# A change to a kernel

A Trainium2 kernel in raw Bass. Each change is traced through the code before it is run; then its result is given, and at the end why.

## The inputs

The reference program's inputs, by name, type and shape:

~~~text
L0_attn_x: float32 [4, 2048, 256]
L0_attn_qkv_w: float32 [256, 768]
L0_attn_qkv_b: float32 [768]
L0_attn_out_w: float32 [256, 256]
L0_attn_out_b: float32 [256]
L0_ffn_gate_w: float32 [16, 256]
L0_ffn_gate_bias: float32 [16]
L0_ffn_w1: float32 [16, 192, 256]
L0_ffn_w2: float32 [16, 256, 192]
L0_ffn_w3: float32 [16, 192, 256]
L0_ffn_ws1: float32 [192, 256]
L0_ffn_ws2: float32 [256, 192]
L0_ffn_ws3: float32 [192, 256]
L0_c: float32 [4, 256]
L0_wmod: float32 [256, 1536]
~~~

## The kernel

This version passes the check below. Parts that the changes do not touch are left out, as marked.

~~~python
from contextlib import ExitStack
import numpy as np
# ... lines 3 to 8 stand in the diff
AX = mybir.AxisListType
B, T, D, H, HD = 4, 2048, 256, 16, 16
N = B * T
# ... lines 12 to 17 stand in the diff
    ENGINES = ("sync", "tensor", "vector", "scalar", "gpsimd")
    def __init__(self, nc, ctx):
        self.nc, self.ctx = nc, ctx
        self.q = {e: [] for e in self.ENGINES}
        self.sem, self.count = {}, {}
    def add(self, engine, fn, after=(), mark=None, dma=False):
        if mark is not None:
            if mark not in self.sem:
                self.sem[mark] = self.ctx.enter_context(self.nc.semaphore(mark))
                self.count[mark] = 0
            self.count[mark] += 16 if dma else 1
        flat = [x for t in after if t is not None for x in ([t] if isinstance(t[0], str) else t)]
        self.q[engine].append((fn, tuple(flat), mark, 16 if dma else 1))
        return None if mark is None else (mark, self.count[mark])
# ... lines 32 to 35 left out
    def play(self, engine, eng):
        seen = {}
        for fn, after, mark, inc in self.q[engine]:
            for name, value in after:
                if seen.get(name, 0) < value:
                    eng.wait_ge(self.sem[name], value)
# ... lines 42 to 45 left out
            if mark is not None:
                ins.then_inc(self.sem[mark], inc)
class Arena:
    def __init__(self, nc, start):
        self.nc, self.at, self.n = nc, start, 0
    def __call__(self, name, shape, dt):
        size = int(np.prod(shape[1:])) * (2 if dt == BF16 else 4)
        size = (size + 31) // 32 * 32
# ... lines 54 to 79 stand in the diff
        ce = A("ce", [128, 2, 4], F32)
        cd = A("cd", [128, 2, 4], F32)
        cr = A("cr", [128, 2, 4], F32)
        sc = A("sc", [128, 2, 4], F32)
        scb = A("scb", [128, 2, 4, 128], F32)
# ... lines 85 to 90 stand in the diff
        bvB = A("bvB", [128, 2, 256], F32)
        rC = A("rC", [128, T], F32)
        rS = A("rS", [128, T], F32)
# ... lines 94 to 100 left out
        ta = A("ta", [128, 2, 512], F32)
# ... lines 102 to 106 left out
        def load(dst, src, mark):
            return Q.add("sync", lambda e: e.dma_start(dst, src), mark=mark, dma=True)
# ... lines 109 to 116 left out
        tx = {0: load_x(0), 1: load_x(1)}
# ... lines 118 to 136 left out
        Q.add("vector", lambda e: e.tensor_copy(ident[:, :], cons[:, 0, :]), mark="c_k")
        Q.add("vector", lambda e: e.tensor_copy(sel[:, :], cons[:, 1, :]), mark="c_k")
        Q.add("vector", lambda e: e.tensor_copy(identb[:, :], cons[:, 0, :]), mark="c_k")
        Q.add("vector", lambda e: e.tensor_copy(m1[:, :], cons[:, 2, :]), mark="c_k")
        Q.add("vector", lambda e: e.tensor_copy(m2[:, :], cons[:, 3, :]), mark="c_k")
# ... lines 142 to 157 stand in the diff
        for n, (kind, dst) in enumerate(((2, GA), (5, GB))):
            for b in range(4):
                bank = 3 + b if n == 0 else 3 + b
                for k in (0, 1):
                    t = Q.add("tensor", lambda e, n=n, k=k, b=b, kind=kind: e.matmul(
                        PB[:, 3 + b // 2 + 2 * n, 256 * (b % 2):256 * (b % 2) + 256], scb[:, k, b, :],
                        wm_s[:, k, kind * 256:kind * 256 + 256], start=k == 0, stop=k == 1),
                        after=[t_scb, t_mT], mark="m_gate")
            src = PB[:, 3 + 2 * n:5 + 2 * n, :].rearrange("p a (b d) -> p (a b) d", d=256)
# ... lines 167 to 171 left out
            t = Q.add("vector", lambda e, dst=dst: e.tensor_tensor(gneg[:, :, :], dst[:, :, :], gneg[:, :, :], ALU.max),
                      after=[t], mark="c_g")
            t = Q.add("vector", lambda e: e.tensor_scalar(gneg[:, :, :], gneg[:, :, :], 0.25, None, ALU.max),
                      after=[t], mark="c_g")
            t = Q.add("vector", lambda e, dst=dst: e.scalar_tensor_tensor(
# ... lines 177 to 182 stand in the diff
        hT_free = [None, None]
        r_free = [None, None]
        pe_free = None
# ... lines 186 to 189 left out
        for c in range(16):
# ... lines 191 to 205 left out
            for f in (0, 1):
                for i in range(4):
                    tt = Q.add("tensor", lambda e, i=i, f=f, s=s: e.transpose(
                        PB[:, f, 128 * i:128 * i + 128], xn[:, s, i, 128 * f:128 * f + 128], ident[:, :]),
                        after=[t, t_k, tp_free[f]], mark="tp")
                th = Q.add("scalar", lambda e, f=f, s=s, b=b: e.activation(
# ... lines 212 to 237 left out
            for z in (0, 1):
                lo, hi = 2 + 2 * z, 3 + 2 * z
# ... lines 240 to 250 left out
            t1 = Q.add("scalar", lambda e, s=s: e.activation(pt[:, s, 0], r[:, s], ACT.Copy), after=[t, pt_free[s]], mark="p_hi")
            t2 = Q.add("gpsimd", lambda e, s=s: e.tensor_tensor(pe_[:, :, :], r[:, s], pt[:, s, 0], ALU.subtract),
# ... lines 253 to 265 left out
        A.at = phase_start
# ... lines 267 to 388 left out
        def group(g):
# ... lines 390 to 396 left out
            def st(p, c, kt):
# ... lines 398 to 400 left out
                for jj in (0, 1):
# ... lines 402 to 405 left out
                    if diag:
                        tk = Q.add("tensor", lambda e, j=j: e.matmul(
# ... lines 408 to 414 left out
            def pv(c, kt, pair):
                ob_ = nchunk[0] % 2
                bank = 6 + ob_
                for j in range(4):
                    pb, te, o0, n = pair[j // 2]
                    h = 4 * gi + j
                    tk = Q.add("tensor", lambda e, j=j, pb=pb, o0=o0, n=n, h=h: e.matmul(
# ... lines 422 to 426 left out
                if kt == 4 * c + 3:
# ... lines 428 to 430 left out
                    def norm():
                        td = Q.add("tensor", lambda e: e.matmul(PB[:, bank, :], sel[:, :], osb[:, :], start=True, stop=True,
# ... lines 433 to 450 left out
            for i, (c, kt) in enumerate(steps):
                want = min(len(mu), -(-len(mu) * (i + 1) // 37))
                p0 = st(0, c, kt)
                half = (want - done) // 2
# ... lines 455 to 469 left out
            for x_ in pend:
                tk = pv(*x_)
# ... lines 472 to 477 left out
            if gi == 3:
                assert not proj
                proj.extend(proj_units(b))
        for g in range(16):
            group(g)
# ... lines 483 to 501 stand in the diff
        st6f = A("st6f", [128, 2, 6], F32)
        mvf = A("mvf", [128, 2, 2], F32)
# ... lines 504 to 675 stand in the diff
        def _(eng):
# ... lines 677 to 682 stand in the diff
            Q.play("vector", eng)
        @block.scalar
        def _(eng):
            Q.play("scalar", eng)
        @block.gpsimd
        def _(eng):
            Q.play("gpsimd", eng)
def tables():
    inv = (1.0 / (np.float32(10000.0) ** (np.arange(0, HD, 2, dtype=np.float32) / np.float32(HD)))).astype(np.float32)
    fr = np.arange(T, dtype=np.float32)[:, None] * inv[None, :]
    rope = np.concatenate([np.sin(fr.astype(np.float64)), np.cos(fr.astype(np.float64))], -1).astype(np.float32)
    s, c = rope[:, 0::2].T, rope[:, 1::2].T
    k = np.arange(128)
    cons = np.zeros((128, 4, 128), np.float32)
    cons[:, 0, :] = np.eye(128, dtype=np.float32)
# ... lines 698 to 704 stand in the diff
    from concourse.bass_utils import run_bass_kernel_spmd
    a = np.ascontiguousarray
    qkv_w, qkv_b = np.asarray(L0_attn_qkv_w), np.asarray(L0_attn_qkv_b)
    head = np.arange(H)[:, None] * HD
    cols = [(z * D + head + 2 * np.arange(8)[None, :] + o).reshape(-1) for z in (0, 1) for o in (0, 1)]
    wo = np.zeros((4, 4, 32, D), np.float32)
    wo[:, :, 0:HD, :] = np.asarray(L0_attn_out_w).reshape(4, 4, HD, D)
    w1 = np.concatenate([np.asarray(L0_ffn_w1), np.asarray(L0_ffn_ws1)[None]], 0)
# ... lines 713 to 719 stand in the diff
        "wv": a(qkv_w[:, 2 * D:]),
        "bqk": a(np.stack([qkv_b[c] for c in cols], 1)),
        "bv": a(qkv_b[2 * D:]),
        "wo": a(wo.reshape(4, 128, D).transpose(1, 0, 2)),
        "ob": a(np.asarray(L0_attn_out_b)),
        "gw": a(np.asarray(L0_ffn_gate_w).T),
        "gbias": a(np.asarray(L0_ffn_gate_bias)),
        "w13": a(w13),
        "w2": a(w2.transpose(2, 0, 1)),
        "cT": a(np.asarray(L0_c).T.reshape(2, 128, B).transpose(1, 0, 2)),
        "wmod": a(np.asarray(L0_wmod)),
# ... lines 731 to 736 stand in the diff
            for n, v in arrays.items()}
    args["out"] = nc.dram_tensor("out_0", (N, D), F32, kind="ExternalOutput").ap()
    program(nc, **args)
    got = run_bass_kernel_spmd(nc, [{f"in_{n}": v for n, v in arrays.items()}], core_ids=[0])
    return got.results[0]["out_0"].reshape(B, T, D)
~~~

## The check

Each version is built for the chip and then run in the instruction-level simulator with its race detector on. The run must end, and the outputs must be finite and agree with the reference within bounds. A version can fail by a data race, a semaphore race, a deadlock, NaN or inf, wrong values, a read of memory that it has not written, or a refusal by the build. The simulator fills memory that was never written with NaN and refuses most reads of bytes that still belong to an earlier tile.

## Change 1, to the kernel above

~~~diff
--- before.py
+++ after.py
@@ -3,6 +3,8 @@
 import concourse.bass as bass
 from concourse import mybir
 F32 = mybir.dt.float32
+I32 = mybir.dt.int32
+U32 = mybir.dt.uint32
 BF16 = mybir.dt.bfloat16
 ALU = mybir.AluOpType
 ACT = mybir.ActivationFunctionType
@@ -12,6 +14,10 @@
 NT = N // 128
 E, I, G = 16, 192, 4
 NE = E + 1
+TOPK = 4
+PARTS = 2
+PT = NT // PARTS
+NI = PT * TOPK + E - 1
 BIG = 1e30
 EPS = 1e-5
 class Queues:
@@ -54,26 +60,31 @@
         t = self.nc.alloc_sbuf_tensor_at(name, shape, dt, offset=self.at)
         self.at += size
         return t
-def program(nc, x, wqk, wv, bqk, bv, wo, ob, gw, gbias, w13, w2, cT, wmod, ropec, ropes, consts, out):
+def program(nc, x, wqk, wv, bqk, bv, wo, ob, gw, gbias, w13, w2, cT, wmod, ropec, ropes, consts, fconst, out):
     parts_d = nc.dram_tensor("qk_parts", [B, H, 2, 3, HD, T], BF16, kind="Internal").ap()
     v_d = nc.dram_tensor("v_rows", [B, 128, T // 128, H * 17], F32, kind="Internal").ap()
     x1_d = nc.dram_tensor("x1_rows", [N, D], F32, kind="Internal").ap()
+    x2_d = nc.dram_tensor("x2_rows", [N, D], F32, kind="Internal").ap()
+    mod_d = nc.dram_tensor("mod_rows", [2, B, D], F32, kind="Internal").ap()
+    xg_d = [nc.dram_tensor(f"x_slots{p}", [(NI + 1 + E) * 128, D], F32, kind="Internal").ap() for p in range(PARTS)]
+    y_d = [nc.dram_tensor(f"y_slots{p}", [NI * 128, D], F32, kind="Internal").ap() for p in range(PARTS)]
     with ExitStack() as ctx:
         Q = Queues(nc, ctx)
         PB = ctx.enter_context(nc.psum_tensor("PB", [128, 8, 512], F32))
         probe = nc.sbuf_base
         A = Arena(nc, (int(probe) + 1023) // 1024 * 1024)
         ident = A("ident", [128, 128], F32)
+        mhalf = A("mhalf", [128, 4], F32)
+        GB = A("GB", [128, 4, 256], F32)
+        ffn_start = A.at
         sel = A("sel", [128, 128], F32)
         identb = A("identb", [128, 128], BF16)
         m1 = A("m1", [128, 128], BF16)
         m2 = A("m2", [128, 128], BF16)
-        mT = A("mT", [128, 8, 4], F32)
+        mT = A("mT", [128, 4, 4], F32)
         GA = A("GA", [128, 4, 256], F32)
-        GB = A("GB", [128, 4, 256], F32)
         obB = A("obB", [128, 256], F32)
         wo_s = A("wo_s", [128, 4, 256], F32)
-        mhalf = A("mhalf", [128, 4], F32)
         phase_start = A.at
         wm_s = A("wm_s", [128, 2, 1536], F32)
         cT_s = A("cT_s", [128, 2, 4], F32)
@@ -85,6 +96,7 @@
         cons = A("cons", [128, 4, 128], F32)
         gneg = A("gneg", [128, 4, 256], F32)
         gsg = A("gsg", [128, 4, 256], F32)
+        mrow = A("mrow", [1, 2, 4, 256], F32)
         wqk_s = A("wqk_s", [128, 2, 512], F32)
         wv_s = A("wv_s", [128, 2, 256], F32)
         bqk_s = A("bqk_s", [128, 4], F32)
@@ -142,16 +154,16 @@
         t_half = Q.add("vector", lambda e: e.memset(mhalf[:, :], -0.5), mark="c_k")
         t_k = t_half
         Q.add("vector", lambda e: e.memset(vst[:, :, :, :, 16:17], 1.0), mark="c_k")
-        for n, (kind, f) in enumerate([(k, f) for k in (0, 1, 3, 4) for f in (0, 1)]):
+        for n, (kind, f) in enumerate([(k, f) for k in (0, 1) for f in (0, 1)]):
             for k in (0, 1):
                 col = kind * 256 + f * 128
                 t = Q.add("tensor", lambda e, n=n, k=k, col=col: e.matmul(
                     PB[:, 7, 4 * n:4 * n + 4], wm_s[:, k, col:col + 128], sc[:, k, :], start=k == 0, stop=k == 1),
                     after=[t_mod, t_sc], mark="m_mod")
         t_m = t
-        t = Q.add("vector", lambda e: e.tensor_copy(mT[:, :, :], PB[:, 7, 0:32].rearrange("p (n b) -> p n b", b=4)),
+        t = Q.add("vector", lambda e: e.tensor_copy(mT[:, :, :], PB[:, 7, 0:16].rearrange("p (n b) -> p n b", b=4)),
                   after=[t_m], mark="c_m")
-        for n in (2, 3, 6, 7):
+        for n in (2, 3):
             t = Q.add("vector", lambda e, n=n: e.tensor_scalar(mT[:, n, :], mT[:, n, :], 1.0, None, ALU.add),
                       after=[t], mark="c_m")
         t_mT = t
@@ -177,6 +189,19 @@
                 out=dst[:, :, :], in0=gsg[:, :, :], scalar=-1.0, in1=gneg[:, :, :], op0=ALU.add, op1=ALU.mult),
                 after=[t], mark="c_g")
             t_gate = t
+        for n, kind in enumerate((3, 4)):
+            for b in range(4):
+                for k in (0, 1):
+                    t = Q.add("tensor", lambda e, n=n, k=k, b=b, kind=kind: e.matmul(
+                        PB[:, 3 + b // 2 + 2 * n, 256 * (b % 2):256 * (b % 2) + 256], scb[:, k, b, :],
+                        wm_s[:, k, kind * 256:kind * 256 + 256], start=k == 0, stop=k == 1),
+                        after=[t_gate], mark="m_gate")
+            src = PB[0:1, 3 + 2 * n:5 + 2 * n, :].rearrange("p a (b d) -> p (a b) d", d=256)
+            t = Q.add("vector", lambda e, n=n, src=src: e.tensor_scalar(mrow[:, n], src, float(n), None, ALU.add),
+                      after=[t], mark="c_g")
+        t_gate = t
+        Q.add("sync", lambda e: e.dma_start(mod_d.rearrange("(o n) b d -> o n b d", o=1), mrow[:, :, :, :]),
+              after=[t], mark="w_mod", dma=True)
         tp_free = [None, None]
         qk_free = [None] * 4
         v_free = [None] * 2
@@ -483,19 +508,47 @@
         for emit in proj:
             emit()
         done_a = Q.everything()
-        A.at = phase_start
+        A.at = ffn_start
         W13 = A("W13", [128, 2, NE, 2 * I], F32)
         W2 = A("W2", [128, NE, 2, 256], F32)
-        h2T = A("h2T", [128, NT, 2, 128], F32)
-        L = A("L", [128, NT, 16], F32)
-        sg = A("sg", [128, NT, 16], F32)
-        sb_ = A("sb_", [128, NT, 16], F32)
-        rk = A("rk", [128, NT, 16], F32)
-        cm = A("cm", [128, NT, 16], F32)
-        gs = A("gs", [128, NT, 4], F32)
-        gt = A("gt", [128, NT, 4], F32)
-        gr = A("gr", [128, NT, 4], F32)
-        wsum = A("wsum", [128, NT], F32)
+        h2 = A("h2", [128, NT, 256], F32)
+        yg_at = A.at
+        modB = A("modB", [128, 2, 2, 256], F32)
+        L = A("L", [128, PT, 16], F32)
+        xs = A("xs", [128, 2, 256], F32)
+        after_yg, A.at = A.at, yg_at
+        yg = A("yg", [128, 2, 4, 256], F32)
+        assert A.at == after_yg
+        sg = A("sg", [128, PT, 16], F32)
+        sb_ = A("sb_", [128, PT, 16], F32)
+        rk = A("rk", [128, PT, 16], F32)
+        cm = A("cm", [128, PT, 16], F32)
+        selb = A("selb", [128, PT, 16], BF16)
+        slot = A("slot", [128, PT, 16], F32)
+        sa = A("sa", [128, PT, 16], F32)
+        gs = A("gs", [128, PT, 4], F32)
+        gt = A("gt", [128, PT, 4], F32)
+        gr = A("gr", [128, PT, 4], F32)
+        wsum = A("wsum", [128, PT], F32)
+        cnt = A("cnt", [128, 16], F32)
+        ntile = A("ntile", [128, 16], F32)
+        cend = A("cend", [128, 2, 16], F32)
+        fc_s = A("fc_s", [128, PT + 3 + NI + E], F32)
+        spare = fc_s[:, PT + 3 + NI:PT + 3 + NI + E]
+        k128, tix = fc_s[:, 0:PT + 1], fc_s[0:1, PT + 1:PT + 2 + NI]
+        iotas_s = fc_s[:, PT + 2 + NI:PT + 3 + NI]
+        tie = A("tie", [1, NI + 1], F32)
+        tic = A("tic", [1, NI + 1], F32)
+        tile_e = A("tile_e", [1, PARTS, NI + 1], I32)
+        zr = A("zr", [128, 256], F32)
+        zidx = A("zidx", [128, 16], F32)
+        zpad = A("zpad", [128, 16], F32)
+        zidu = A("zidu", [128, PARTS, 16], U32)
+        sidx = A("sidx", [128, PT, 4], F32)
+        sidu = A("sidu", [128, PARTS, PT, 4], U32)
+        wts = A("wts", [128, PARTS, PT, 4], F32)
+        utri = A("utri", [128, 128], BF16)
+        onesb = A("onesb", [128, 128], BF16)
         gw_s = A("gw_s", [128, 2, 16], F32)
         gbB = A("gbB", [128, 16], F32)
         xf = A("xf", [128, 2, 256], F32)
@@ -504,172 +557,391 @@
         vef = A("vef", [128, 2], F32)
         rsf = A("rsf", [128, 2], F32)
         xnf = A("xnf", [128, 2, 256], F32)
+        lT = A("lT", [128, 2, 128], F32)
+        xq = A("xq", [128, 3, 256], F32)
+        xT = A("xT", [128, 2, 2, 128], F32)
         sl = A("sl", [128, 2, I], F32)
         ha = A("ha", [128, 2, I], F32)
         haT = A("haT", [128, 2, 2, 128], F32)
         yo = A("yo", [128, 2, 256], F32)
+        ticmp = sa[:, :, :].rearrange("p t e -> p (t e)").rearrange("p (e t) -> p e t", e=16)
+        yc, x2 = xnf, xf
         for e in Q.ENGINES:
             Q.pause(e, done_a)
+        load(gw_s[:, :, :], gw.rearrange("(k p) n -> p k n", p=128), "l_gw")
+        load(fc_s[:, :], fconst, "l_gw")
+        t_gw = load(gbB[:, :], gbias.partition_broadcast(128), "l_gw")
+        t_zr = Q.add("gpsimd", lambda e: e.memset(zr[:, :], 0.0), mark="f_z")
+        t_on = Q.add("gpsimd", lambda e: e.memset(onesb[:, :], 1.0), mark="f_o")
+        t_ut = Q.add("gpsimd", lambda e: e.affine_select(
+            out=utri[:, :], in_=onesb[:, :], compare_op=ALU.is_gt, fill=0.0, base=0, pattern=[[1, 128]],
+            channel_multiplier=-1), after=[t_on], mark="f_u")
+        modb_free = [None]
+        t_ew = [None]
         xf_free = [None, None]
-        def load_x1(i):
-            return Q.add("sync", lambda e: e.dma_start(xf[:, i % 2], x1_d[128 * i:128 * i + 128, :]),
-                         after=[xf_free[i % 2]], mark=f"l_x1{i % 2}", dma=True)
-        load(gw_s[:, :, :], gw.rearrange("(k p) n -> p k n", p=128), "l_gw")
-        t_gw = load(gbB[:, :], gbias.partition_broadcast(128), "l_gw")
-        tx = {0: load_x1(0), 1: load_x1(1)}
-        load(W13[:, 0], w13[0], "l_ew")
-        load(W13[:, 1], w13[1], "l_ew")
-        load(W2[:, :, 0, :], w2[0:128], "l_ew")
-        t_ew = load(W2[0:64, :, 1, :], w2[128:192], "l_ew")
-        tpf = [None] * 2
+        xf_n = [0]
         xnf_free = [None, None]
-        l_free = [None, None]
-        for i in range(NT):
-            b, s = i // 16, i % 2
-            t = Q.add("vector", lambda e, s=s: e.bn_stats(st6f[:, s], xf[:, s]), after=[tx[i]], mark="ln2")
-            t = Q.add("vector", lambda e, s=s: e.bn_aggr(mvf[:, s], st6f[:, s]), after=[t], mark="ln2")
-            t = Q.add("vector", lambda e, s=s: e.tensor_scalar(vef[:, s:s + 1], mvf[:, s, 1:2], EPS, None, ALU.add),
-                      after=[t], mark="ln2")
-            t = Q.add("gpsimd", lambda e, s=s: e.tensor_tensor(rsf[:, s:s + 1], vef[:, s:s + 1], mhalf[:, 0:1], ALU.pow),
-                      after=[t], mark="rs2")
-            t = Q.add("vector", lambda e, s=s: e.tensor_scalar(
-                xnf[:, s], xf[:, s], mvf[:, s, 0:1], rsf[:, s:s + 1], ALU.subtract, ALU.mult),
-                after=[t, xnf_free[s]], mark="xn2")
-            xf_free[s] = t
-            if i + 2 < NT:
-                tx[i + 2] = load_x1(i + 2)
-            for f in (0, 1):
-                tt = Q.add("tensor", lambda e, f=f, s=s: e.transpose(
-                    PB[:, s, 128 * f:128 * f + 128], xnf[:, s, 128 * f:128 * f + 128], ident[:, :]),
-                    after=[t, tpf[s]], mark="tp2")
-            xnf_free[s] = tt
-            for f in (0, 1):
-                th = Q.add("scalar", lambda e, f=f, s=s, b=b, i=i: e.activation(
-                    h2T[:, i, f, :], PB[:, s, 128 * f:128 * f + 128], ACT.Identity, bias=mT[:, 4 + f, b:b + 1],
-                    scale=mT[:, 6 + f, b:b + 1]), after=[tt], mark="h2T")
-            tpf[s] = th
-            for f in (0, 1):
-                tl = Q.add("tensor", lambda e, f=f, i=i: e.matmul(
-                    PB[:, 2 + i // 32, 16 * (i % 32):16 * (i % 32) + 16], h2T[:, i, f, :], gw_s[:, f, :],
-                    start=f == 0, stop=f == 1), after=[th, t_gw], mark="lg")
-        t_h2 = th
-        def vec(fn, after):
-            return Q.add("vector", fn, after=after, mark="rt")
-        lg = PB[:, 2:4, :].rearrange("p a (t e) -> p (a t) e", e=16)
-        t = Q.add("scalar", lambda e: e.activation(sg[:, :, :], lg, ACT.Exp, scale=-1.0), after=[tl], mark="sge")
-        t = vec(lambda e: e.tensor_scalar(rk[:, :, :], sg[:, :, :], 1.0, None, ALU.add), [t])
-        t = vec(lambda e: e.reciprocal(sg[:, :, :], rk[:, :, :]), [t])
-        t = vec(lambda e: e.tensor_tensor(sb_[:, :, :], sg[:, :, :], gbB[:, :].unsqueeze(1).broadcast_to([128, NT, 16]), ALU.add), [t, t_gw])
-        m4 = sb_[:, :, :].rearrange("p t (g m) -> p t g m", m=4)
-        first = True
-        for a in range(4):
-            for c in range(a + 1, 4):
-                t = vec(lambda e, a=a, c=c, d=gs if first else gt: e.tensor_tensor(d[:, :, :], m4[:, :, :, a], m4[:, :, :, c], ALU.add), [t])
-                if not first:
-                    t = vec(lambda e: e.tensor_tensor(gs[:, :, :], gs[:, :, :], gt[:, :, :], ALU.max), [t])
-                first = False
-        t = vec(lambda e: e.memset(gr[:, :, :], 0.0), [t])
-        t = vec(lambda e: e.memset(rk[:, :, :], 0.0), [t])
-        def ranks(vals, rank, tmp, n, t):
-            for d in range(1, n):
-                lo = vals[:, :, 0:n - d]
-                hi = vals[:, :, d:n]
-                t = vec(lambda e, lo=lo, hi=hi, d=d: e.tensor_tensor(tmp[:, :, 0:n - d], lo, hi, ALU.is_ge), [t])
-                t = vec(lambda e, d=d: e.tensor_tensor(rank[:, :, d:n], rank[:, :, d:n], tmp[:, :, 0:n - d], ALU.add), [t])
-                t = vec(lambda e, d=d: e.tensor_tensor(rank[:, :, 0:n - d], rank[:, :, 0:n - d], tmp[:, :, 0:n - d], ALU.subtract), [t])
-                t = vec(lambda e, d=d: e.tensor_scalar(rank[:, :, 0:n - d], rank[:, :, 0:n - d], 1.0, None, ALU.add), [t])
-            return t
-        t = ranks(gs, gr, gt, 4, t)
-        t = vec(lambda e: e.tensor_scalar(gr[:, :, :], gr[:, :, :], 2.0, None, ALU.is_lt), [t])
-        t = vec(lambda e: e.tensor_scalar(gt[:, :, :], gr[:, :, :], -1.0, BIG, ALU.add, ALU.mult), [t])
-        t = vec(lambda e: e.tensor_tensor(m4, m4, gr[:, :, :].unsqueeze(3).broadcast_to([128, NT, 4, 4]), ALU.mult), [t])
-        t = vec(lambda e: e.tensor_tensor(m4, m4, gt[:, :, :].unsqueeze(3).broadcast_to([128, NT, 4, 4]), ALU.add), [t])
-        t = ranks(sb_, rk, cm, 16, t)
-        t = vec(lambda e: e.tensor_scalar(rk[:, :, :], rk[:, :, :], 4.0, None, ALU.is_lt), [t])
-        t = vec(lambda e: e.tensor_tensor(cm[:, :, :], rk[:, :, :], sg[:, :, :], ALU.mult), [t])
-        t = vec(lambda e: e.tensor_reduce(wsum[:, :], cm[:, :, :], AX.X, ALU.add), [t])
-        t = vec(lambda e: e.tensor_scalar(wsum[:, :], wsum[:, :], 1e-20, None, ALU.add), [t])
-        t = vec(lambda e: e.reciprocal(wsum[:, :], wsum[:, :]), [t])
-        t = vec(lambda e: e.tensor_tensor(cm[:, :, :], cm[:, :, :], wsum[:, :].unsqueeze(2).broadcast_to([128, NT, 16]), ALU.mult), [t])
-        t_cm = vec(lambda e: e.tensor_scalar(cm[:, :, :], cm[:, :, :], 2.5, None, ALU.mult), [t])
+        b7_free = [None]
+        lT_free = [None]
+        ready = {}
+        def norm_rows(p):
+            for n in (0, 1):
+                tm = Q.add("sync", lambda e, n=n: e.dma_start(
+                    modB[:, n], mod_d[n, 2 * p:2 * p + 2].partition_broadcast(128)),
+                    after=[modb_free[0]], mark="l_mb", dma=True)
+            tl = {}
+            def load_x1(t):
+                i, k = p * PT + t, t % 2
+                return Q.add("sync", lambda e: e.dma_start(xf[:, k], x1_d[128 * i:128 * i + 128, :]),
+                             after=[xf_free[k]], mark=f"l_x1{k}", dma=True)
+            tl[0], tl[1] = load_x1(0), load_x1(1)
+            for z in range(E):
+                pass
+            if p == 0:
+                load(W13[:, 0], w13[0], "l_ew")
+                load(W13[:, 1], w13[1], "l_ew")
+                load(W2[:, :, 0, :], w2[0:128], "l_ew")
+                t_ew[0] = load(W2[0:64, :, 1, :], w2[128:192], "l_ew")
+            for t_ in range(PT):
+                i, k, bb = p * PT + t_, t_ % 2, t_ // 16
+                t = Q.add("vector", lambda e, k=k: e.bn_stats(st6f[:, k], xf[:, k]), after=[tl[t_]], mark="ln2")
+                t = Q.add("vector", lambda e, k=k: e.bn_aggr(mvf[:, k], st6f[:, k]), after=[t], mark="ln2")
+                t = Q.add("vector", lambda e, k=k: e.tensor_scalar(vef[:, k:k + 1], mvf[:, k, 1:2], EPS, None, ALU.add),
+                          after=[t], mark="ln2")
+                t = Q.add("gpsimd", lambda e, k=k: e.tensor_tensor(rsf[:, k:k + 1], vef[:, k:k + 1], mhalf[:, 0:1], ALU.pow),
+                          after=[t], mark="rs2")
+                yield
+                t = Q.add("vector", lambda e, k=k: e.tensor_scalar(
+                    xnf[:, k], xf[:, k], mvf[:, k, 0:1], rsf[:, k:k + 1], ALU.subtract, ALU.mult),
+                    after=[t, xnf_free[k]], mark="xn2")
+                xf_free[k] = t
+                if t_ + 2 < PT:
+                    tl[t_ + 2] = load_x1(t_ + 2)
+                t = Q.add("gpsimd", lambda e, k=k, bb=bb: e.tensor_tensor(xnf[:, k], xnf[:, k], modB[:, 1, bb], ALU.mult),
+                          after=[t, tm], mark="md2")
+                t = Q.add("gpsimd", lambda e, k=k, bb=bb, i=i: e.tensor_tensor(h2[:, i], xnf[:, k], modB[:, 0, bb], ALU.add),
+                          after=[t], mark="md2")
+                xnf_free[k] = t
+                ready[i] = t
+                for f in (0, 1):
+                    tt = Q.add("tensor", lambda e, f=f, i=i: e.transpose(
+                        PB[:, 7, 128 * f:128 * f + 128], h2[:, i, 128 * f:128 * f + 128], ident[:, :]),
+                        after=[t, b7_free[0]], mark="tp2")
+                tc = Q.add("scalar", lambda e: e.activation(lT[:, :, :], PB[:, 7, 0:256].rearrange("p (f q) -> p f q", f=2), ACT.Copy),
+                           after=[tt, lT_free[0]], mark="lT")
+                for f in (0, 1):
+                    tg = Q.add("tensor", lambda e, f=f: e.matmul(PB[:, 7, 256:272], lT[:, f, :], gw_s[:, f, :],
+                                                                 start=f == 0, stop=f == 1), after=[tc, t_gw], mark="lg")
+                lT_free[0] = tg
+                b7_free[0] = Q.add("scalar", lambda e, t_=t_: e.activation(L[:, t_, :], PB[:, 7, 256:272], ACT.Copy),
+                                   after=[tg, l_free[0]], mark="L")
+                yield
+            modb_free[0] = t
+            ready["L", p] = b7_free[0]
+        l_free = [None]
+        def route(p):
+            last = [ready["L", p]]
+            def vec(fn, *more):
+                last[0] = Q.add("vector", fn, after=[last[0], *more], mark="rt")
+            last[0] = Q.add("scalar", lambda e: e.activation(sg[:, :, :], L[:, :, :], ACT.Exp, scale=-1.0),
+                            after=[last[0], ready.get(("rt", p - 1))], mark="sge")
+            l_free[0] = last[0]
+            vec(lambda e: e.tensor_scalar(rk[:, :, :], sg[:, :, :], 1.0, None, ALU.add))
+            vec(lambda e: e.reciprocal(sg[:, :, :], rk[:, :, :]))
+            vec(lambda e: e.tensor_tensor(sb_[:, :, :], sg[:, :, :], gbB[:, :].unsqueeze(1).broadcast_to([128, PT, 16]), ALU.add), t_gw)
+            m4 = sb_[:, :, :].rearrange("p t (g m) -> p t g m", m=4)
+            first = True
+            for a in range(4):
+                for c in range(a + 1, 4):
+                    vec(lambda e, a=a, c=c, d=gs if first else gt: e.tensor_tensor(d[:, :, :], m4[:, :, :, a], m4[:, :, :, c], ALU.add))
+                    if not first:
+                        vec(lambda e: e.tensor_tensor(gs[:, :, :], gs[:, :, :], gt[:, :, :], ALU.max))
+                    first = False
+                    yield
+            vec(lambda e: e.memset(gr[:, :, :], 0.0))
+            vec(lambda e: e.memset(rk[:, :, :], 0.0))
+            def ranks(vals, rank, tmp, n):
+                for d in range(1, n):
+                    lo, hi = vals[:, :, 0:n - d], vals[:, :, d:n]
+                    vec(lambda e, lo=lo, hi=hi, d=d: e.tensor_tensor(tmp[:, :, 0:n - d], lo, hi, ALU.is_ge))
+                    vec(lambda e, d=d: e.tensor_tensor(rank[:, :, d:n], rank[:, :, d:n], tmp[:, :, 0:n - d], ALU.add))
+                    vec(lambda e, d=d: e.scalar_tensor_tensor(
+                        out=rank[:, :, 0:n - d], in0=rank[:, :, 0:n - d], scalar=1.0, in1=tmp[:, :, 0:n - d],
+                        op0=ALU.add, op1=ALU.subtract))
+                    yield
+            yield from ranks(gs, gr, gt, 4)
+            vec(lambda e: e.tensor_scalar(gr[:, :, :], gr[:, :, :], 2.0, None, ALU.is_lt))
+            vec(lambda e: e.tensor_scalar(gt[:, :, :], gr[:, :, :], -1.0, BIG, ALU.add, ALU.mult))
+            vec(lambda e: e.tensor_tensor(m4, m4, gr[:, :, :].unsqueeze(3).broadcast_to([128, PT, 4, 4]), ALU.mult))
+            vec(lambda e: e.tensor_tensor(m4, m4, gt[:, :, :].unsqueeze(3).broadcast_to([128, PT, 4, 4]), ALU.add))
+            yield
+            yield from ranks(sb_, rk, cm, 16)
+            vec(lambda e: e.tensor_scalar(selb[:, :, :], rk[:, :, :], 4.0, None, ALU.is_lt))
+            t_sel = last[0]
+            vec(lambda e: e.tensor_tensor(cm[:, :, :], selb[:, :, :], sg[:, :, :], ALU.mult))
+            vec(lambda e: e.tensor_reduce(wsum[:, :], cm[:, :, :], AX.X, ALU.add))
+            vec(lambda e: e.tensor_scalar(wsum[:, :], wsum[:, :], 1e-20, None, ALU.add))
+            vec(lambda e: e.reciprocal(wsum[:, :], wsum[:, :]))
+            vec(lambda e: e.tensor_tensor(cm[:, :, :], cm[:, :, :], wsum[:, :].unsqueeze(2).broadcast_to([128, PT, 16]), ALU.mult))
+            vec(lambda e: e.tensor_scalar(cm[:, :, :], cm[:, :, :], 2.5, None, ALU.mult))
+            yield
+            flat = selb[:, :, :].rearrange("p t e -> p (t e)")
+            t1 = Q.add("tensor", lambda e: e.matmul(PB[:, 7, 0:16 * PT], onesb[:, :], flat, start=True, stop=True),
+                       after=[t_sel, t_on, b7_free[0]], mark="pf")
+            last[0] = t1
+            pst = PB[:, 7, 0:16 * PT].rearrange("p (t e) -> p t e", e=16)
+            vec(lambda e: e.tensor_copy(sa[:, :, :], pst))
+            t2 = Q.add("tensor", lambda e: e.matmul(PB[:, 7, 0:16 * PT], utri[:, :], flat, start=True, stop=True),
+                       after=[last[0], t_ut], mark="pf")
+            last[0] = t2
+            vec(lambda e: e.tensor_tensor(slot[:, :, :], pst, sa[:, :, :], ALU.subtract))
+            b7_free[0] = last[0]
+            bufs = [sa, sb_]
+            d = 1
+            while d < PT:
+                a_, b_ = bufs
+                vec(lambda e, a_=a_, b_=b_, d=d: e.tensor_copy(b_[:, 0:d, :], a_[:, 0:d, :]))
+                vec(lambda e, a_=a_, b_=b_, d=d: e.tensor_tensor(b_[:, d:PT, :], a_[:, d:PT, :], a_[:, 0:PT - d, :], ALU.add))
+                bufs = [b_, a_]
+                d *= 2
+                yield
+            inc = bufs[0]
+            vec(lambda e: e.tensor_tensor(slot[:, :, :], slot[:, :, :], inc[:, :, :], ALU.add))
+            vec(lambda e: e.tensor_copy(cnt[:, :], inc[:, PT - 1, :]))
+            vec(lambda e: e.tensor_tensor(ticmp, cnt[:, :].unsqueeze(2).broadcast_to([128, 16, PT]),
+                                          k128[:, 0:PT].unsqueeze(1).broadcast_to([128, 16, PT]), ALU.is_gt))
+            vec(lambda e: e.tensor_reduce(ntile[:, :], ticmp, AX.X, ALU.add))
+            yield
+            vec(lambda e: e.tensor_copy(cend[:, 0, :], ntile[:, :]))
+            cur, d = 0, 1
+            while d < 16:
+                vec(lambda e, cur=cur, d=d: e.tensor_copy(cend[:, 1 - cur, 0:d], cend[:, cur, 0:d]))
+                vec(lambda e, cur=cur, d=d: e.tensor_tensor(cend[:, 1 - cur, d:16], cend[:, cur, d:16], cend[:, cur, 0:16 - d], ALU.add))
+                cur, d = 1 - cur, 2 * d
+            ce_, base = cend[:, cur, :], cend[:, 1 - cur, :]
+            vec(lambda e: e.tensor_tensor(base, ce_, ntile[:, :], ALU.subtract))
+            vec(lambda e: e.tensor_scalar(base, base, 128.0, None, ALU.mult))
+            yield
+            vec(lambda e: e.tensor_tensor(slot[:, :, :], slot[:, :, :], base.unsqueeze(1).broadcast_to([128, PT, 16]), ALU.add))
+            vec(lambda e: e.tensor_tensor(zidx[:, :], base, cnt[:, :], ALU.add))
+            vec(lambda e: e.scalar_tensor_tensor(out=zidx[:, :], in0=zidx[:, :], scalar=iotas_s[:, 0:1], in1=spare[:, :],
+                                                 op0=ALU.add, op1=ALU.subtract))
+            vec(lambda e: e.scalar_tensor_tensor(out=zpad[:, :], in0=ntile[:, :], scalar=128.0, in1=cnt[:, :],
+                                                 op0=ALU.mult, op1=ALU.subtract))
+            vec(lambda e: e.tensor_scalar(zpad[:, :], zpad[:, :], iotas_s[:, 0:1], None, ALU.is_gt))
+            vec(lambda e: e.tensor_tensor(zidx[:, :], zidx[:, :], zpad[:, :], ALU.mult))
+            vec(lambda e: e.tensor_tensor(zidu[:, p, :], zidx[:, :], spare[:, :], ALU.add))
+            for z in range(E):
+                t_z = Q.add("gpsimd", lambda e, z=z: e.indirect_dma_start(
+                    xg_d[p][:, :], bass.IndirectOffsetOnAxis(zidu[:, p, z:z + 1], 0), zr[:, :], None),
+                    after=[last[0], t_tail[p], t_zr], mark=f"w_z{p}", dma=True)
+            yield
+            for j in range(TOPK):
+                for src, dst in ((slot, sidx[:, :, j]), (cm, wts[:, p, :, j])):
+                    vec(lambda e, src=src, j=j: e.scalar_tensor_tensor(
+                        out=sa[:, :, :], in0=rk[:, :, :], scalar=float(j), in1=src[:, :, :], op0=ALU.is_equal, op1=ALU.mult))
+                    vec(lambda e, dst=dst: e.tensor_reduce(dst, sa[:, :, :], AX.X, ALU.add))
+                yield
+            vec(lambda e: e.tensor_copy(sidu[:, p], sidx[:, :, :]))
+            t_six = last[0]
+            vec(lambda e: e.memset(tie[:, :], 0.0))
+            for z in range(E):
+                vec(lambda e, z=z: e.tensor_scalar(tic[:, :], tix[:, :], ce_[0:1, z:z + 1], None, ALU.is_ge))
+                vec(lambda e: e.tensor_tensor(tie[:, :], tie[:, :], tic[:, :], ALU.add))
+                if z % 3 == 2:
+                    yield
+            vec(lambda e: e.tensor_copy(tile_e[:, p, :], tie[:, :]))
+            ready["rt", p] = last[0]
+            for t_ in range(PT):
+                for j in range(TOPK):
+                    ts_ = Q.add("gpsimd", lambda e, t_=t_, j=j: e.indirect_dma_start(
+                        xg_d[p][:, :], bass.IndirectOffsetOnAxis(sidu[:, p, t_, j:j + 1], 0), h2[:, p * PT + t_, :], None),
+                        after=[t_six, t_z, ready[p * PT + t_]], mark=f"w_s{p}", dma=True)
+                if t_ % 8 == 7:
+                    yield
+            ready["slots", p] = ts_
+            yield
+        xT_free = [None] * 2
+        xq_free = [None] * 3
+        xT_psum = [None] * 2
         gu_free = [None] * 2
         sl_free = [None] * 2
         ha_free = [None] * 2
         ht_free = [None] * 2
         haT_free = [None] * 2
-        y_free = [None] * 2
+        y_free = [None]
         yo_free = [None] * 2
-        n = 0
-        down = []
-        for i in range(NT):
-            b = i // 16
-            tl = load_x1(i) if False else Q.add(
-                "sync", lambda e, i=i: e.dma_start(xf[:, i % 2], x1_d[128 * i:128 * i + 128, :]),
-                after=[xf_free[i % 2]], mark=f"l_x1{i % 2}", dma=True)
-            for ex in range(NE):
-                k, k3 = n % 2, n % 2
-                n += 1
-                for f in (0, 1):
-                    t = Q.add("tensor", lambda e, i=i, f=f, ex=ex, k3=k3: e.matmul(
-                        PB[:, k3, 0:2 * I], h2T[:, i, f, :], W13[:, f, ex, :], start=f == 0, stop=f == 1),
-                        after=[t_h2, t_ew, gu_free[k3], t_cm], mark="gu")
-                ts = Q.add("scalar", lambda e, k=k, k3=k3: e.activation(sl[:, k], PB[:, k3, 0:I], ACT.Silu),
-                           after=[t, sl_free[k]], mark="sl")
-                if ex < E:
-                    tw = Q.add("vector", lambda e, i=i, ex=ex, k=k, k3=k3: e.scalar_tensor_tensor(
-                        out=ha[:, k], in0=sl[:, k], scalar=cm[:, i, ex:ex + 1], in1=PB[:, k3, I:2 * I],
-                        op0=ALU.mult, op1=ALU.mult), after=[ts, ha_free[k], t_cm], mark="ha")
-                else:
-                    tw = Q.add("vector", lambda e, k=k, k3=k3: e.tensor_tensor(
-                        ha[:, k], sl[:, k], PB[:, k3, I:2 * I], ALU.mult), after=[ts, ha_free[k]], mark="ha")
-                gu_free[k3] = sl_free[k] = tw
-                def rest(i=i, ex=ex, k=k, tw=tw, b=b, tl=tl):
-                    ba, bb = 2 + k, 4 + k
-                    Q.add("tensor", lambda e: e.transpose(PB[:, ba, 0:128], ha[:, k, 0:128], ident[:, :]),
-                          after=[tw, ht_free[k]], mark="ht")
-                    tt = Q.add("tensor", lambda e: e.transpose(PB[0:64, bb, 0:128], ha[:, k, 128:192], ident[:, :]),
-                               mark="ht")
-                    ha_free[k] = tt
-                    ta_ = Q.add("scalar", lambda e: e.activation(haT[:, k, 0, :], PB[:, ba, 0:128], ACT.Copy),
-                                after=[tt, haT_free[k]], mark="haT_a")
-                    tb_ = Q.add("vector", lambda e: e.tensor_copy(haT[0:64, k, 1, :], PB[0:64, bb, 0:128]),
-                                after=[tt, haT_free[k]], mark="haT_b")
-                    ht_free[k] = None
-                    def dn():
-                        yb = 6 + i % 2
-                        Q.add("tensor", lambda e: e.matmul(PB[:, yb, 0:256], haT[:, k, 0, :], W2[:, ex, 0, :],
-                                                           start=ex == 0, stop=False), after=[ta_, y_free[i % 2] if ex == 0 else None], mark="dn")
-                        td = Q.add("tensor", lambda e: e.matmul(PB[:, yb, 0:256], haT[0:64, k, 1, :], W2[0:64, ex, 1, :],
-                                                                start=False, stop=ex == NE - 1), after=[tb_], mark="dn")
-                        haT_free[k] = td
-                        if ex == NE - 1:
-                            s = i % 2
-                            ty = Q.add("vector", lambda e: e.tensor_tensor(yo[:, s], PB[:, yb, 0:256], GB[:, b], ALU.mult),
-                                       after=[td, yo_free[s]], mark="yo")
-                            y_free[s] = ty
-                            ty = Q.add("vector", lambda e: e.tensor_tensor(yo[:, s], yo[:, s], xf[:, s], ALU.add),
-                                       after=[ty, tl], mark="yo")
-                            xf_free[s] = ty
-                            yo_free[s] = Q.add("sync", lambda e: e.dma_start(out[128 * i:128 * i + 128, :], yo[:, s]),
-                                               after=[ty], mark=f"w_o{s}", dma=True)
-                    ht_free[k] = (ta_, tb_)
-                    return dn
-                down.append([2, rest])
-                for x_ in list(down):
-                    x_[0] -= 1
-                    if x_[0] == 0:
-                        down.remove(x_)
-                        f_ = x_[1]()
-                        if isinstance(f_, type(rest)) and f_ is not None:
-                            down.append([1, f_])
-        while down:
-            for x_ in list(down):
-                x_[0] -= 1
-                if x_[0] <= 0:
-                    down.remove(x_)
-                    f_ = x_[1]()
-                    if f_ is not None:
-                        down.append([1, f_])
+        xs_free = [None] * 2
+        written = {}
+        regs = {}
+        def job_load(n, job):
+            kind, p, i = job
+            if kind == "x":
+                return Q.add("sync", lambda e: e.dma_start(xq[:, n % 3], xg_d[p][128 * i:128 * i + 128, :]),
+                             after=[ready["slots", p], xq_free[n % 3]], mark=f"l_q{n % 3}", dma=True)
+            return Q.add("sync", lambda e: e.dma_start(xs[:, i % 2], x1_d[128 * i:128 * i + 128, :]),
+                         after=[xs_free[i % 2]], mark=f"l_s{i % 2}", dma=True)
+        def job_in(n, job, tl):
+            kind, p, i = job
+            k = n % 2
+            src = xq[:, n % 3] if kind == "x" else h2[:, i]
+            for f in (0, 1):
+                t = Q.add("tensor", lambda e, f=f: e.transpose(PB[:, k, 128 * f:128 * f + 128], src[:, 128 * f:128 * f + 128], ident[:, :]),
+                          after=[tl if kind == "x" else ready[i], xT_psum[k]], mark="jt")
+            if kind == "x":
+                xq_free[n % 3] = t
+            t = Q.add("scalar", lambda e: e.activation(xT[:, k], PB[:, k, 0:256].rearrange("p (f q) -> p f q", f=2), ACT.Copy),
+                      after=[t, xT_free[k]], mark="xT")
+            xT_psum[k] = t
+            return t
+        RB = 8
+        def expert_of(job, eng):
+            kind, p, i = job
+            if kind != "x":
+                return None
+            if (p, i) not in regs:
+                names = [pe_regs[j] for j in range(RB)]
+                eng.load(names[:min(RB, NI + 1 - i)], tile_e[0:1, p, i:min(i + RB, NI + 1)])
+                for j in range(RB):
+                    regs[p, i + j] = eng.snap(pe_regs[j], min_val=0, max_val=E)
+            return regs[p, i]
+        pe_regs = []
+        def job_gate(n, job, tx):
+            kind, p, i = job
+            k = n % 2
+            for f in (0, 1):
+                def mm(e, f=f):
+                    ex = expert_of(job, e)
+                    w = W13[:, f, E, :] if ex is None else W13[:, f, bass.ds(ex, 1), :]
+                    return e.matmul(PB[:, 2 + k, 0:2 * I], xT[:, k, f, :], w, start=f == 0, stop=f == 1)
+                t = Q.add("tensor", mm, after=[tx, t_ew[0], gu_free[k], ready["rt", p] if kind == "x" else None], mark="gu")
+            xT_free[k] = t
+            ts = Q.add("scalar", lambda e: e.activation(sl[:, k], PB[:, 2 + k, 0:I], ACT.Silu), after=[t, sl_free[k]], mark="sl")
+            t = Q.add("vector", lambda e: e.tensor_tensor(ha[:, k], sl[:, k], PB[:, 2 + k, I:2 * I], ALU.mult),
+                      after=[ts, ha_free[k]], mark="ha")
+            gu_free[k] = sl_free[k] = t
+            return t
+        def job_turn(n, job, th):
+            k = n % 2
+            Q.add("tensor", lambda e: e.transpose(PB[:, 4 + k, 0:128], ha[:, k, 0:128], ident[:, :]), after=[th, ht_free[k]], mark="ht")
+            t = Q.add("tensor", lambda e: e.transpose(PB[0:64, 4 + k, 128:256], ha[:, k, 128:192], ident[:, :]), mark="ht")
+            ha_free[k] = t
+            Q.add("scalar", lambda e: e.activation(haT[:, k, 0, :], PB[:, 4 + k, 0:128], ACT.Copy), after=[t, haT_free[k]], mark="haT")
+            t = Q.add("scalar", lambda e: e.activation(haT[0:64, k, 1, :], PB[0:64, 4 + k, 128:256], ACT.Copy), mark="haT")
+            ht_free[k] = t
+            return t
+        def job_down(n, job, ta, tl):
+            kind, p, i = job
+            k = n % 2
+            def mm(e, half):
+                ex = expert_of(job, e)
+                rows = slice(0, 128) if half == 0 else slice(0, 64)
+                w = W2[rows, E, half, :] if ex is None else W2[rows, bass.ds(ex, 1), half, :]
+                return e.matmul(PB[:, 6, 0:256], haT[rows, k, half, :], w, start=half == 0, stop=half == 1)
+            Q.add("tensor", lambda e: mm(e, 0), after=[ta, y_free[0]], mark="dn")
+            t = Q.add("tensor", lambda e: mm(e, 1), mark="dn")
+            haT_free[k] = t
+            if kind == "x":
+                t = Q.add("vector", lambda e: e.tensor_copy(yo[:, k], PB[:, 6, 0:256]), after=[t, yo_free[k]], mark="yo")
+                y_free[0] = t
+                yo_free[k] = Q.add("sync", lambda e: e.dma_start(y_d[p][128 * i:128 * i + 128, :], yo[:, k]), after=[t],
+                                   mark=f"w_y{p}{k}", dma=True)
+                written["y", p, k] = yo_free[k]
+            else:
+                t = Q.add("vector", lambda e: e.tensor_tensor(yo[:, k], PB[:, 6, 0:256], GB[:, i // 16], ALU.mult),
+                          after=[t, yo_free[k]], mark="yo")
+                y_free[0] = t
+                t = Q.add("gpsimd", lambda e: e.tensor_tensor(yo[:, k], yo[:, k], xs[:, i % 2], ALU.add), after=[t, tl], mark="yx")
+                xs_free[i % 2] = t
+                yo_free[k] = Q.add("sync", lambda e: e.dma_start(x2_d[128 * i:128 * i + 128, :], yo[:, k]), after=[t],
+                                   mark=f"w_x2{p}{k}", dma=True)
+                written["x2", p, k] = yo_free[k]
+        yg_free = [None] * 2
+        yc_free = [None] * 2
+        x2_free = [None] * 2
+        def combine(p):
+            wy = [written[what, q, k] for what in ("y", "x2") for q in range(p + 1) for k in (0, 1)]
+            wy += [written["x2", PARTS - 1, k] for k in (0, 1)]
+            for t_ in range(PT):
+                i, k = p * PT + t_, t_ % 2
+                tx2 = Q.add("sync", lambda e, i=i, k=k: e.dma_start(x2[:, k], x2_d[128 * i:128 * i + 128, :]),
+                            after=[x2_free[k], ready["L", PARTS - 1], written["x2", p, 0], written["x2", p, 1]], mark=f"l_x2{k}", dma=True)
+                for j in range(TOPK):
+                    tg = Q.add("gpsimd", lambda e, t_=t_, j=j, k=k: e.indirect_dma_start(
+                        yg[:, k, j, :], None, y_d[p][:, :], bass.IndirectOffsetOnAxis(sidu[:, p, t_, j:j + 1], 0)),
+                        after=[*wy, yg_free[k]], mark=f"l_yg{k}", dma=True)
+                yield
+                t = Q.add("vector", lambda e, t_=t_, k=k: e.tensor_scalar(yc[:, k], yg[:, k, 0, :], wts[:, p, t_, 0:1], None, ALU.mult),
+                          after=[tg, yc_free[k], ready["L", PARTS - 1], ready["rt", p]], mark="cb")
+                for j in range(1, TOPK):
+                    t = Q.add("vector", lambda e, t_=t_, k=k, j=j: e.scalar_tensor_tensor(
+                        out=yc[:, k], in0=yg[:, k, j, :], scalar=wts[:, p, t_, j:j + 1], in1=yc[:, k], op0=ALU.mult, op1=ALU.add),
+                        after=[t], mark="cb")
+                yg_free[k] = t
+                t = Q.add("vector", lambda e, k=k, i=i: e.tensor_tensor(yc[:, k], yc[:, k], GB[:, i // 16], ALU.mult), after=[t], mark="cb")
+                t = Q.add("vector", lambda e, k=k: e.tensor_tensor(yc[:, k], yc[:, k], x2[:, k], ALU.add), after=[t, tx2], mark="cb")
+                x2_free[k] = t
+                yc_free[k] = Q.add("sync", lambda e, i=i, k=k: e.dma_start(out[128 * i:128 * i + 128, :], yc[:, k]),
+                                   after=[t], mark=f"w_o{k}", dma=True)
+                yield
+        t_tail = {}
+        for p in range(PARTS):
+            for z in range(PT * TOPK, NI + 1):
+                t_tail[p] = Q.add("sync", lambda e, p=p, z=z: e.dma_start(xg_d[p][128 * z:128 * z + 128, :], zr[:, :]),
+                                  after=[t_zr], mark=f"w_t{p}", dma=True)
+        lag = []
+        count = [0]
+        def run(jobs, *pumps):
+            pumps = [[g, 0.0, r] for g, r in pumps]
+            n0 = count[0]
+            rows = {}
+            def ahead(m):
+                if m < len(jobs) and jobs[m][0] == "x":
+                    rows[m] = job_load(n0 + m, jobs[m])
+            ahead(0)
+            ahead(1)
+            for m, job in enumerate([*jobs, None, None, None]):
+                if job is not None:
+                    n = count[0]
+                    count[0] += 1
+                    lag.append([n, job, 0, None, rows.get(m)])
+                for x_ in list(lag):
+                    n, jb, st_, tk, tl = x_
+                    if st_ == 0:
+                        x_[3] = job_in(n, jb, tl)
+                        ahead(m + 2)
+                    elif st_ == 1:
+                        x_[3] = job_gate(n, jb, tk)
+                    elif st_ == 2:
+                        x_[3] = job_turn(n, jb, tk)
+                        if jb[0] == "s":
+                            x_[4] = job_load(n, jb)
+                    else:
+                        job_down(n, jb, tk, tl)
+                        lag.remove(x_)
+                    x_[2] += 1
+                for g in pumps:
+                    g[1] += g[2]
+                    while g[1] >= 1:
+                        g[1] -= 1
+                        next(g[0], None)
+            for g in pumps:
+                for _ in g[0]:
+                    pass
+        def chain(*gens):
+            for g in gens:
+                yield from g
+        def drain(g):
+            for _ in g:
+                pass
+        drain(norm_rows(0))
+        shared = [[("s", p, p * PT + t_) for t_ in range(PT)] for p in range(PARTS)]
+        routed = [[("x", p, i) for i in range(NI)] for p in range(PARTS)]
+        run(shared[0], (chain(route(0), norm_rows(1)), 4))
+        run(shared[1], (route(1), 1.5))
+        run(routed[0])
+        run(routed[1], (combine(0), 0.5))
+        drain(combine(1))
         Q.pause("sync", [(k, v) for k, v in Q.everything() if k.startswith("w_")])
         block = ctx.enter_context(nc.Block())
         @block.sync
@@ -677,6 +949,7 @@
             Q.play("sync", eng)
         @block.tensor
         def _(eng):
+            pe_regs.extend(eng.alloc_register(f"expert{j}") for j in range(RB))
             Q.play("tensor", eng)
         @block.vector
         def _(eng):
@@ -698,7 +971,12 @@
     cons[:, 1, :] = k[:, None] == 32 * (k[None, :] // 32) + 16
     cons[:, 2, :] = np.where(k[None, :] > k[:, None], np.float32(-BIG), np.float32(0))
     cons[:, 3, :] = np.where(k[:, None] > k[None, :], np.float32(-BIG), np.float32(0))
-    return np.ascontiguousarray(np.tile(c, (16, 1))), np.ascontiguousarray(np.tile(s, (16, 1))), cons
+    fcon = np.zeros((128, PT + 3 + NI + E), np.float32)
+    fcon[:, 0:PT + 1] = 128 * np.arange(PT + 1)
+    fcon[:, PT + 1:PT + 2 + NI] = np.arange(NI + 1)
+    fcon[:, PT + 2 + NI] = k
+    fcon[:, PT + 3 + NI:] = (NI + 1 + np.arange(E)[None, :]) * 128 + k[:, None]
+    return np.ascontiguousarray(np.tile(c, (16, 1))), np.ascontiguousarray(np.tile(s, (16, 1))), cons, fcon
 def kernel(L0_attn_x, L0_attn_qkv_w, L0_attn_qkv_b, L0_attn_out_w, L0_attn_out_b, L0_ffn_gate_w, L0_ffn_gate_bias,
            L0_ffn_w1, L0_ffn_w2, L0_ffn_w3, L0_ffn_ws1, L0_ffn_ws2, L0_ffn_ws3, L0_c, L0_wmod):
     import concourse.bacc as bacc
@@ -713,7 +991,7 @@
     w3 = np.concatenate([np.asarray(L0_ffn_w3), np.asarray(L0_ffn_ws3)[None]], 0)
     w2 = np.concatenate([np.asarray(L0_ffn_w2), np.asarray(L0_ffn_ws2)[None]], 0)
     w13 = np.concatenate([w1, w3], 1).transpose(2, 0, 1).reshape(2, 128, NE, 2 * I)
-    ropec, ropes, cons = tables()
+    ropec, ropes, cons, fcon = tables()
     arrays = {
         "x": a(np.asarray(L0_attn_x).reshape(N, D)),
         "wqk": a(qkv_w[:, np.concatenate(cols)]),
@@ -731,6 +1009,7 @@
         "ropec": ropec,
         "ropes": ropes,
         "consts": cons,
+        "fconst": fcon,
     }
     nc = bacc.Bacc("TRN2", target_bir_lowering=False, num_devices=1)
     args = {n: nc.dram_tensor(f"in_{n}", v.shape, mybir.dt.from_np(v.dtype), kind="ExternalInput").ap()
~~~

### Trace

1. Hunks in order.
- Constants: TOPK=4, PARTS=2, PT=32, NI=32*4+15=143.
- New DRAM: `x2_d`, `mod_d`, `xg_d` (160 tiles of 128 rows), `y_d` (143 tiles).
- Arena: `ident`, `mhalf`, `GB` move below `ffn_start`; `mT` halves; `mrow` adds 8192 B to phase A.
- Modulation: kinds 3 and 4 leave `mT` and become rows through banks 3-6, `mrow`, `mod_d`.
- FFN allocations: per-part routing tables, and `yg` laid over `modB`, `L`, `xs`.
- FFN code: `norm_rows`, `route`, jobs in banks 0-6, bank 7 for logits and prefixes, indirect scatters and gathers, `combine`.
- Tensor block: eight registers. Tables: `fconst`, 194 columns.

2. SBUF in the FFN, in bytes. Base 512+32+4096=4640. `W13` 52224, `W2` 34816, `h2` 65536: 157216. The `yg` region 8192: 165408. Here `modB` 4096 + `L` 2048 + `xs` 2048 = 8192, so the assert holds. `sg`..`cm` 8192, `selb` 1024, `slot`+`sa` 4096, group tables 1536, `wsum` 128: 180384. `cnt`,`ntile`,`cend` 256, `fc_s` 800, `tie`+`tic` 1152, `tile_e` 1152, `zr` 1024: 184768. Index tables and weights 2816, bf16 masks 512, `gw_s`+`gbB` 192: 188288. `xf` 2048, statistics 160, `xnf` 2048, `lT` 1024, `xq` 3072, `xT` 2048, `sl`+`ha` 3072, `haT`+`yo` 4096: 205856. The Trainium skill (SBUF) gives about 208 KiB, 212992, so 7136 B remain less the arena start. The phase A total cannot be formed, as its allocations are partly left out.

3. Does `mT` still serve attention? Old indices 0-3 were kinds 0 and 1; `for n in (2, 3)` adds one to kind 1 as before. `PB[:, 7, 0:16]` is exactly the four groups written.

4. Do the new row matmuls collide in PSUM? n=0 writes banks 3,4, n=1 writes 5,6, all `after=[t_gate]`, the last op of a chain that consumed the earlier gate values. The vector read of 3,4 meets tensor writes only in 5,6. Later chunk matmuls need `xn`, whose statistics follow on the vector queue; the producing lines 191-205 are left out. `float(n)` gives kind 3 plus 0 and kind 4 plus 1, matching `modB[:, 0]` added and `modB[:, 1]` multiplied.

5. Who still reads attention buffers above `ffn_start`? Every engine pauses on `done_a = Q.everything()` first, and `w_mod` is counted there, so `mod_d` and `x1_d` are ordered before their loads. `ident`, `mhalf`, `GB` lie below the reset.

6. `norm_rows(0)`: t_=0 uses `xf[:,0]`, gpsimd `pow`, vector `xnf`, two gpsimd ops waiting on `tm`, then transposes in bank 7. Copy to `lT`, logits in 256:272, copy to `L`, then `b7_free`. t_=1 waits it before bank 7. At t_=31 no load is added. `l_x1{k}` loads wait `xf_free`, so one is in flight per semaphore. GpSimd touches only SBUF. For p=1, `2*p:2*p+2` gives batches 2 and 3 and i//16 agrees with 2p+bb.

7. Routing arithmetic. `affine_select` keeps -k+m>0, so `utri` yields counts of earlier partitions. `slot` = that minus the tile total; adding the inclusive scan over tiles gives the index within the expert. The scan makes 5 swaps (d=1,2,4,8,16), so `inc` is `sb_`, and `ticmp` over `sa` destroys nothing live. `cnt > 128*j` for j=0..31 gives ceil(cnt/128), cnt at most 4096. The expert scan has four turns, so `ce_` is half 0 and `base` half 1. The prefix output is 16*32=512 fp32, exactly one bank; `t2` waits for the copy of `t1`'s output.

8. Can an `x` tile hold unwritten rows? 16384 choices fill at least 128 tiles and at most 143. Tiles 128..143 are zeroed by the `t_tail` writes. Padding inside a used tile: row base+cnt+k where k < ntile*128-cnt; other lanes go to (144+z)*128+k, at most 159*128+127=20479, the last row of `xg_d`. Distinct z have distinct spare rows; within one scatter the rows differ by lane k, so each scatter has unique indices, as the DMA page demands. Padding waits `t_tail[p]`, token scatters wait `t_z` at its total, 256. Tile loads wait `ready["slots", p]`, the total 128*16=2048. Ranks are distinct by construction (ties give one +1 and one +0), so the four slots of a token differ. Closed.

9. Expert registers. `tie` counts experts with ce_ <= tile; an unused tile gives 16, the shared expert, on zero rows: legal in `W13` with 17 entries. The waits include `ready["rt", p]` before the function containing `eng.load` runs. At i=8 the eight registers are reloaded by gate(8) in iteration 9; down(7) follows in iteration 10. Does it see tile 15's expert? `regs[p, i + j] = eng.snap(...)` was taken at the load, and down uses the snapped value; snap is the stated way to make a value that survives a rewrite. Last batch: i=136, min(8, 144-136)=8. Closed on that statement.

10. Job pipeline. Iteration m runs down(m-3), turn(m-2), gate(m-1), in(m), oldest first. Slots by n%2: in(n+2) waits `xT_psum` and `xT_free` from gate(n), iteration n+1. `xq`: the load of n+2 shares slot with n-1, whose transposes set `xq_free` earlier. Banks: 0/1 in, 2/3 gate, 4/5 turn, 6 down with `y_free[0]`. In turn, both transposes precede the first copy by the token of the second. Three `None` entries finish the final job. Vector instructions read at most one PSUM tensor. `xs`: load(i+2) in iteration i+4, `xs_free` set in i+3. Since each token exists before its waiter is queued, no cycle of waits can arise.

11. Rereading step 9's neighbour: is `tile_e` or `sidu` overwritten by `route(1)`? Both are indexed by p. `L` for part 1 waits `l_free`; `sg` waits `ready["rt", 0]`. `cm`, `slot` and `rk` are read only by vector ops. `wts` and `zidu` are indexed by p too.

12. `yg` over live bytes. `combine(0)` first runs inside `run(routed[1])`. `yg[:,0]` covers `modB`, `yg[:,1]` covers `L` and `xs`. The gathers wait both `written["x2", 1, k]`: those stores follow the last `xs` reads and, through h2 of part 1, the `modB` reads. The `L` read by part 1's Exp precedes `t_six`, for which gpsimd already waited when scattering part 1. All closed. `yc` over `xnf` and `x2` over `xf` wait `ready["L", 1]`, after the last transposes of part 1.

13. Shared semaphores. Four gathers raise `l_yg{k}` by 64; the wait takes the fourth total, and the next group waits `yg_free[k]`. Stores `w_y{p}{k}` are each waited by `yo_free` before the buffer is reused, and `combine` waits final totals. No partial value of several DMAs is waited upon; each mark has one issuing engine.

14. Result: out = x1 + GB*shared + GB*sum of weighted rows, the old sum regrouped. Weights carry 2.5/wsum in both. Masks in bf16 are 0 or 1, exact; indices stay below 2^24 for the fp32 to uint32 conversion.

15. No fault is found. The riskiest new access is the gather into `yg` over `L`, `xs` and `modB`, closed by `wy += [written["x2", PARTS - 1, k] for k in (0, 1)]` with the earlier scatter wait on `t_six`. What remains is phase A space with 8192 more bytes and builder acceptance of the dynamic operands. The forecast is that the version passes.

Verdict before the run: it passes the check (chance of passing: 80 in 100).

### Result

The version passed the check.

## Why change 1 passed

A near version failed with a data race:

~~~text
RaceCondition: Single-core race (core 0)
WRITE(x_slots0) without proper synchronization with prior op WRITE(x_slots0) that updates w_z0 to 48, but this WRITE only waited on w_z0 >= 0. Both are SDMA packets (numbered per (queue, engine) ring, over the whole run, in the order their producers registered them): prior is packet #130 on SWDGE queue 0 (qPoolDynamic) engine 1; current is packet #131 on SWDGE queue 0 (qPoolDynamic) engine 0: different SDMA engines of one queue, and nothing but a waited semaphore orders packets across engines. Remedy: wait the earlier DMA's semaphore before issuing the later one, or keep every packet of one de [cut]
[cut]
~~~

From that version to this one:

~~~diff
--- before.py
+++ after.py
@@ -67,5 +67,5 @@
     x2_d = nc.dram_tensor("x2_rows", [N, D], F32, kind="Internal").ap()
     mod_d = nc.dram_tensor("mod_rows", [2, B, D], F32, kind="Internal").ap()
-    xg_d = [nc.dram_tensor(f"x_slots{p}", [(NI + 1) * 128, D], F32, kind="Internal").ap() for p in range(PARTS)]
+    xg_d = [nc.dram_tensor(f"x_slots{p}", [(NI + 1 + E) * 128, D], F32, kind="Internal").ap() for p in range(PARTS)]
     y_d = [nc.dram_tensor(f"y_slots{p}", [NI * 128, D], F32, kind="Internal").ap() for p in range(PARTS)]
     with ExitStack() as ctx:
@@ -534,5 +534,6 @@
         ntile = A("ntile", [128, 16], F32)
         cend = A("cend", [128, 2, 16], F32)
-        fc_s = A("fc_s", [128, PT + 3 + NI], F32)
+        fc_s = A("fc_s", [128, PT + 3 + NI + E], F32)
+        spare = fc_s[:, PT + 3 + NI:PT + 3 + NI + E]
         k128, tix = fc_s[:, 0:PT + 1], fc_s[0:1, PT + 1:PT + 2 + NI]
         iotas_s = fc_s[:, PT + 2 + NI:PT + 3 + NI]
@@ -542,4 +543,5 @@
         zr = A("zr", [128, 256], F32)
         zidx = A("zidx", [128, 16], F32)
+        zpad = A("zpad", [128, 16], F32)
         zidu = A("zidu", [128, PARTS, 16], U32)
         sidx = A("sidx", [128, PT, 4], F32)
@@ -723,5 +725,11 @@
             vec(lambda e: e.tensor_tensor(slot[:, :, :], slot[:, :, :], base.unsqueeze(1).broadcast_to([128, PT, 16]), ALU.add))
             vec(lambda e: e.tensor_tensor(zidx[:, :], base, cnt[:, :], ALU.add))
-            vec(lambda e: e.tensor_scalar(zidu[:, p, :], zidx[:, :], iotas_s[:, 0:1], None, ALU.add))
+            vec(lambda e: e.scalar_tensor_tensor(out=zidx[:, :], in0=zidx[:, :], scalar=iotas_s[:, 0:1], in1=spare[:, :],
+                                                 op0=ALU.add, op1=ALU.subtract))
+            vec(lambda e: e.scalar_tensor_tensor(out=zpad[:, :], in0=ntile[:, :], scalar=128.0, in1=cnt[:, :],
+                                                 op0=ALU.mult, op1=ALU.subtract))
+            vec(lambda e: e.tensor_scalar(zpad[:, :], zpad[:, :], iotas_s[:, 0:1], None, ALU.is_gt))
+            vec(lambda e: e.tensor_tensor(zidx[:, :], zidx[:, :], zpad[:, :], ALU.mult))
+            vec(lambda e: e.tensor_tensor(zidu[:, p, :], zidx[:, :], spare[:, :], ALU.add))
             for z in range(E):
                 t_z = Q.add("gpsimd", lambda e, z=z: e.indirect_dma_start(
@@ -964,8 +972,9 @@
     cons[:, 2, :] = np.where(k[None, :] > k[:, None], np.float32(-BIG), np.float32(0))
     cons[:, 3, :] = np.where(k[:, None] > k[None, :], np.float32(-BIG), np.float32(0))
-    fcon = np.zeros((128, PT + 3 + NI), np.float32)
+    fcon = np.zeros((128, PT + 3 + NI + E), np.float32)
     fcon[:, 0:PT + 1] = 128 * np.arange(PT + 1)
     fcon[:, PT + 1:PT + 2 + NI] = np.arange(NI + 1)
     fcon[:, PT + 2 + NI] = k
+    fcon[:, PT + 3 + NI:] = (NI + 1 + np.arange(E)[None, :]) * 128 + k[:, None]
     return np.ascontiguousarray(np.tile(c, (16, 1))), np.ascontiguousarray(np.tile(s, (16, 1))), cons, fcon
 def kernel(L0_attn_x, L0_attn_qkv_w, L0_attn_qkv_b, L0_attn_out_w, L0_attn_out_b, L0_ffn_gate_w, L0_ffn_gate_bias,
~~~

The easiest break is among the sixteen zero scatters of `route`. Each waits on `last[0]`, `t_tail[p]` and `t_zr`, but never on another zero scatter, so their rows must be disjoint. In the near version every scatter z wrote all 128 rows from `base + cnt`, though an expert's padding is only `ntile*128 - cnt` rows. The rest spilled into the next expert's tiles, where that expert's own zero rows can lie.

The message reports exactly this kind of pair: two writes of `x_slots0`, the prior raising `w_z0` to 48 (the third scatter, 3*16) and the current having waited on `w_z0` only for 0. It does not name the experts. The current write is on the GpSimd queue, and the token scatters wait on the `w_z0` total of 256, so it can only be another zero scatter.

Now `zpad` is 1 only for lanes k below the padding count. Other lanes become `spare`, `(NI + 1 + z) * 128 + k`, in the E tiles added to `xg_d`, the last row being 20479 of 20480. Padding rows stay inside expert z's own tiles, and spare rows differ for every z and k, so no two of the unordered scatters share a row. Token scatters wait on `t_z`.

The rule, in the message and in the Trainium skill on DMA, is that across SDMA engines only a waited completion semaphore orders two DMAs. Both writes of the near version carry zeros; the check failed it for the race, and no output values are shown.

The trace in hindsight. The forecast was right. Step 8 decided it: padding lanes inside the expert's tiles, the rest to distinct spare rows, token scatters behind the full `t_z`. It did not say that the zero scatters have no wait among themselves, which is why disjointness is needed. Step 15 is false in "phase A space with 8192 more bytes": `mrow` adds 8192, but `mT` falls from 128 to 64, so the growth is 8128. Step 9 rested on how `snap` survives a rewrite of `pe_regs`, and step 4 partly on left-out lines. The result settles, for the simulator and build, phase A space, the dynamic expert operands and the `yg` overlay; the chip was not run.

To carry over. When several indirect scatters into one DRAM tensor are issued with no wait between them, work out the full row set of each, unused lanes included, and check that no two sets meet, even where all write the same value.
